# Rebalancing the slot schedule: Q/K stores on one engine, split block reads, later output read-back, reordered vector and tensor work

A Trainium2 kernel in raw Bass, reviewed for correctness before it was run.

## The reference

~~~python
import numpy as np
import jax
import jax.numpy as jnp
def _softmax(x, axis=-1):
    return jax.nn.softmax(x, axis=axis)
def _gelu(x):
    return jax.nn.gelu(x, approximate=True)
def _silu(x):
    return jax.nn.silu(x)
def _sigmoid(x):
    return jax.nn.sigmoid(x)
def _layernorm(x, axis=-1, eps=1e-05):
    m = jnp.mean(x, axis=axis, keepdims=True)
    v = jnp.var(x, axis=axis, keepdims=True)
    return (x - m) / jnp.sqrt(v + eps)
def _scatter_add(tgt, idx, src, axis=0):
    return tgt.at[idx].add(src)
def _segment_sum(src, seg, n):
    return jax.ops.segment_sum(src, seg, n)
kernel_name = 'mk_adj_preln_d1_adj_r2_2ffb13'
def setup_inputs(seed: int=0):
    np.random.seed(seed)
    _w = jnp.asarray
    def _rec_inputs():
        import jax
        import jax.numpy as jnp
        _gk = jax.random.key(seed)
        x = -0.0001538 + 1 * jax.random.normal(jax.random.fold_in(_gk, 1), (64, 128, 384), jnp.float32)
        _a = jax.random.bernoulli(jax.random.fold_in(_gk, 2), 0.125, (64, 128, 128))
        _af = _a.astype(jnp.float32)
        _af = _af * jax.random.uniform(jax.random.fold_in(_gk, 3), (64, 128, 128), jnp.float32, 0.05, 0.999992)
        adj = _af
        return (x, adj)
    x, adj = _rec_inputs()
    def _L0_gnn_setup():
        import jax, jax.numpy as jnp
        import numpy as np
        B, N, D, H = (8, 512, 384, 12)
        HD = D // H
        def _split_heads(x):
            b, n, _ = x.shape
            return x.reshape(b, n, H, HD).transpose(0, 2, 1, 3)
        key = jax.random.key(seed)
        ks = jax.random.split(key, 10)
        input_graph = jax.random.normal(ks[0], (B, N, D), dtype=jnp.float32)
        u = jax.random.uniform(ks[1], (B, N, N), dtype=jnp.float32)
        keep = jax.random.uniform(ks[2], (B, N, N)) < 0.15
        adj = jnp.where(keep, u, 0.0)
        s = 1.0 / np.sqrt(D)
        Wq = jax.random.normal(ks[3], (D, D), dtype=jnp.float32) * s
        bq = jnp.zeros((D,), dtype=jnp.float32)
        Wk = jax.random.normal(ks[4], (D, D), dtype=jnp.float32) * s
        bk = jnp.zeros((D,), dtype=jnp.float32)
        Wv = jax.random.normal(ks[5], (D, D), dtype=jnp.float32) * s
        bv = jnp.zeros((D,), dtype=jnp.float32)
        beta = jnp.asarray(0.1, dtype=jnp.float32)
        return {'input_graph': input_graph, 'adj': adj, 'Wq': Wq, 'bq': bq, 'Wk': Wk, 'bk': bk, 'Wv': Wv, 'bv': bv, 'beta': beta}
    _L0_gnn_all = _L0_gnn_setup()
    _L0_gnn_in = {k: v for k, v in _L0_gnn_all.items() if k in ('Wq', 'bq', 'Wk', 'bk', 'Wv', 'bv', 'beta')}
    del _L0_gnn_all
    return {'x': x, 'adj': adj, 'L0_gnn_Wq': _L0_gnn_in['Wq'], 'L0_gnn_bq': _L0_gnn_in['bq'], 'L0_gnn_Wk': _L0_gnn_in['Wk'], 'L0_gnn_bk': _L0_gnn_in['bk'], 'L0_gnn_Wv': _L0_gnn_in['Wv'], 'L0_gnn_bv': _L0_gnn_in['bv'], 'L0_gnn_beta': _L0_gnn_in['beta']}
def reference(x, adj, L0_gnn_Wq, L0_gnn_bq, L0_gnn_Wk, L0_gnn_bk, L0_gnn_Wv, L0_gnn_bv, L0_gnn_beta):
    import jax
    import jax.numpy as jnp
    def _L0_gnn_ref(input_graph, adj, Wq, bq, Wk, bk, Wv, bv, beta):
        import jax, jax.numpy as jnp
        import numpy as np
        B, N, D, H = (8, 512, 384, 12)
        HD = D // H
        def _split_heads(x):
            b, n, _ = x.shape
            return x.reshape(b, n, H, HD).transpose(0, 2, 1, 3)
        q = _split_heads(input_graph @ Wq + bq)
        k = _split_heads(input_graph @ Wk + bk)
        v = _split_heads(input_graph @ Wv + bv)
        scores = jnp.einsum('bhqd,bhkd->bhqk', q, k) / jnp.sqrt(jnp.asarray(HD, input_graph.dtype))
        adj_e = adj[:, None, :, :]
        scores = scores + beta * adj_e
        scores = jnp.where(adj_e > 0, scores, jnp.asarray(-9000000000000000.0, scores.dtype))
        probs = jax.nn.softmax(scores, axis=-1)
        out = jnp.einsum('bhqk,bhkd->bhqd', probs, v)
        return out.transpose(0, 2, 1, 3).reshape(input_graph.shape[0], input_graph.shape[1], D)
    h = jnp.maximum(_layernorm(x, axis=-1), 0.0)
    x = x + _L0_gnn_ref(h, adj, L0_gnn_Wq, L0_gnn_bq, L0_gnn_Wk, L0_gnn_bk, L0_gnn_Wv, L0_gnn_bv, L0_gnn_beta)
    return x
_drawn_inputs = setup_inputs
def setup_inputs(seed=0):
    import zlib
    import numpy as np
    out = dict(_drawn_inputs(seed))
    spreads = {'L0_gnn_bq': (0.0, 0.8), 'L0_gnn_bk': (0.0, 0.8), 'L0_gnn_bv': (0.0, 0.1)}
    factors = {}
    for name, (base, spread) in spreads.items():
        noise = np.random.default_rng([zlib.crc32(name.encode()), seed]).standard_normal(out[name].shape)
        drawn = base * np.exp(spread * noise) if base else spread * noise
        out[name] = jnp.asarray(drawn.astype(out[name].dtype))
    for name, factor in factors.items():
        out[name] = (out[name] * factor).astype(out[name].dtype)
    return out
~~~

## The kernel before

This version passed the check below.

Parts that the change does not touch are left out, as marked.

~~~python
from contextlib import ExitStack
import concourse.bass as bass
from concourse import mybir
F32 = mybir.dt.float32
F32R = mybir.dt.float32r
ALU = mybir.AluOpType
ACT = mybir.ActivationFunctionType
HEADS = 12
GROUP = 4
EPS = 1e-5
MASKED = -9.0e15
LARGEST = 3.4028234663852886e38
TURN = -1.0
MASK_ORDER = [1, 0, 2, 3]
RING = 8
LOADS = [[0], [1], [2, 3], []]
QK_UNITS = 6
STRETCH_1 = [[(0, 0, 7)], [(1, 4, 9), (2, 0, 2)], [(3, 0, 7)], [(4, 5, 9), (5, 0, 3)]]
STRETCH_2 = [[(0, 7, 9), (1, 0, 4)], [(2, 2, 9)], [(3, 7, 9), (4, 0, 5)], [(5, 3, 9)]]
STORE_1 = [[], [1], [], [4]]
STORE_2 = [[0], [], [3], []]
STORE_0 = [[], [], [2], []]
STORE_V = [[], [], [], [5]]
WARM = [8, 2, 2, 3, 7]
SPLIT_ORDER = [0, 1, 2, 3, 4, 6, 5, 7, 8]
def gnn_attention(nc, x, adj, wq, bq, wk, bk, wv, bv, beta, out):
    B, N, D = x.shape
    HD = D // HEADS
    P = 128
    KC = D // P
    HC = P // HD
    NG = B // GROUP
    SCALE = float(HD) ** -0.5
    assert N == P and D % P == 0 and P % HD == 0 and KC == 3 and HC == 4 and NG == 16
    FIRST_LOOP, LAST_LOOP = 2, NG - 5
    FIRST_F = B - GROUP - 2
    x_v = x.rearrange("(g s) t d -> t g s d", s=GROUP)
    adj_v = adj.rearrange("(g s) q k -> q g s k", s=GROUP)
    with ExitStack() as ctx:
        def sb(name, shape, dt=F32):
            return ctx.enter_context(nc.sbuf_tensor(name, shape, dt))
        def pb(name, shape):
            return ctx.enter_context(nc.psum_tensor(name, shape, F32))
        def sem(name):
            return ctx.enter_context(nc.semaphore(name))
# ... lines 46 to 63 left out
        RUN = 2 * KC * HD
        xhat_blocks = sb("xhat_blocks", [P, 2 * HC * RUN])
        xhat_rows = nc.dram_tensor("xhat_rows", [2, P, HC * RUN], F32, kind="Internal").ap()
# ... lines 67 to 75 left out
        FOUR = HC * HD
        probs_blocks = sb("probs_blocks", [P, HC * FOUR])
        probs_rows = nc.dram_tensor("probs_rows", [2, P, HC * FOUR], F32, kind="Internal").ap()
# ... lines 79 to 85 left out
        SIX = 2 * KC * HD
        out_blocks = sb("out_blocks", [P, HC * SIX])
        out_rows = nc.dram_tensor("out_rows", [2, P, HC * SIX], F32, kind="Internal").ap()
# ... lines 89 to 106 left out
        bn6_ready, stats_ready, eps_added, rstd_ready = sem("bn6_ready"), sem("stats_ready"), sem("eps_added"), sem("rstd_ready")
        xhat_ready, hT_in_psum = sem("xhat_ready"), sem("hT_in_psum")
        rows_written = [sem(f"rows_written{i}") for i in range(2)]
        blocks_moved, hT_ready = [sem(f"blocks_moved{i}") for i in range(2)], sem("hT_ready")
        h_hi_stored, h_lo_stored = sem("h_hi_stored"), sem("h_lo_stored")
        qk_in_psum = sem("qk_in_psum")
        qk_stored_act, qk_stored_dve = sem("qk_stored_act"), sem("qk_stored_dve")
        mask_ready, bias_ready = sem("mask_ready"), sem("bias_ready")
        v_in_psum, v_stored = sem("v_in_psum"), sem("v_stored")
        scores_in_psum, mask_begun = sem("scores_in_psum"), sem("mask_begun")
        masked_one, masked_two, masked = sem("masked_one"), sem("masked_two"), sem("masked")
        probs_ready = [sem(f"probs_ready{m}") for m in range(KC)]
        probs_rows_written, probs_blocks_moved = sem("probs_rows_written"), [sem(f"probs_blocks_moved{i}") for i in range(2)]
# ... lines 120 to 127 left out
        class Slot:
            def __init__(self, i, off, s):
# ... lines 130 to 138 left out
                self.O = 0 <= 4 * (n - 1) + s - 2 < B
                self.F = self.static and n >= NG
                self.L = self.O and not self.E
                self.R = self.E and not self.F
                self.Q = self.A and self.P and not (n == NG - 1 and s == GROUP - 1)
                self.W = self.O and not self.F
                first_f = n == NG and s == 0
                self.moved = [2] * (not self.F and 4 * (n - 1) + s - 4 >= 0) + [2, 1] * first_f
                self.turned = [0] * (self.F and self.O and not self.L)
                self.between = self.A or s == GROUP - 1
                self.scores_first = self.A and self.P and s > 0
                self.par = off % 2
                self.t = self.count(1)
                self.a = self.count(-1)
                self.e = self.a - 1
                self.o = self.a - 2
                if self.static and not self.T:
                    self.t = B
                self.norms, self.stats = [self.count(2)], [self.count(2) + 1]
                if self.static:
# ... lines 159 to 164 left out
                    self.norms, self.stats = [q for q in self.norms if q < B], [q for q in self.stats if q < B]
            def count(self, d):
                return 8 * self.i + (4 * (self.off + d) + self.s)
            def groups(self, d):
                return 2 * self.i + (self.off + d)
            def pairs(self, d):
                return self.i + ((self.off + d) // 2 + 1)
            def units(self, u):
                return 12 * self.i + (QK_UNITS * self.off + u)
            def stored_act(self, u):
                return 10 * self.i + (5 * self.off + max(u + 1, 0))
            def stored_dve(self):
                return 2 * self.i + self.off
            def moved_before(self):
                return 4 * self.i + (2 * (self.off - 1) + (self.s - 1) // 2)
            def ring(self, d, s):
                half, low = (self.off + d) // 2, (self.off + d) % 2
                return ((self.i + half) % (RING // 2)) * (2 * GROUP * D) + (low * GROUP + s) * D
            def written(self, d):
                return 2 * self.i + (self.off - 1 + (self.s - 2 - d) // GROUP)
            def pairs_written(self):
                return 4 * self.i + (2 * (self.off - 1) + (self.s - 2) // 2)
            def place(self, q):
# ... lines 188 to 192 left out
                return (self.par * GROUP + s) % (2 * GROUP), self.ring(2, s) if s < GROUP else self.ring(3, 0)
        def order(q):
            if isinstance(q, int) and 2 <= q // GROUP <= 3:
                return 2 * GROUP + 2 * (q % GROUP) + q // GROUP - 2
# ... lines 197 to 205 left out
        def loads(g):
            return 64 * (g // 2) if g % 2 == 0 else 64 * (g // 2) + 16
        def started(count):
            return not isinstance(count, int) or count > 0
        def blocks_of(tile, s):
# ... lines 211 to 237 left out
        def _(sp):
            def load_first(q):
                sp.dma_start(x_ring[:, q * D:(q + 1) * D], x[q, :, :]).then_inc(x_first[q], 16)
            def load_weights(c, w, first, last, landed):
                sp.dma_start(w_raw[:, :, c * D + first:c * D + last], w.rearrange("(k p) n -> p k n", p=P)[:, :, first:last]).then_inc(landed, 16)
            for q in range(GROUP):
                load_first(q)
# ... lines 245 to 247 left out
            with nc.allow_non_contiguous_dma(reason="bias columns, once"):
                sp.dma_start(bq_raw[:, :], bq.rearrange("(m p) -> p m", p=P)).then_inc(const_loaded, 16)
                sp.dma_start(bk_col[:, :], bk.rearrange("(m p) -> p m", p=P)).then_inc(const_loaded, 16)
            sp.dma_start(bv_rows[:, :], bv.rearrange("(a n) -> a n", a=1).broadcast_to([P, D])).then_inc(const_loaded, 16)
            sp.dma_start(beta_col[:, :], beta.rearrange("(a n) -> a n", a=1).broadcast_to([P, 1])).then_inc(const_loaded, 16)
            load_weights(1, wk, 0, D, w_loaded[1])
            sp.dma_start(x_ring[:, (GROUP + 1) * D:2 * GROUP * D].rearrange("p (s d) -> p s d", s=GROUP - 1), x_v[:, 1, 1:, :]).then_inc(x_loaded[1], 16)
            load_weights(2, wv, 0, D, w_loaded[2])
            def write_rows(pair):
                sp.dma_start(xhat_rows[pair, :, :], xhat_blocks[:, pair * HC * RUN:(pair + 1) * HC * RUN]).then_inc(rows_written[pair], 16)
            def read_blocks(pair):
                at = pair * HC * RUN
                for c in range(HC):
                    came = xhat_rows[pair, :, c * RUN:(c + 1) * RUN].rearrange("(r p) n -> p r n", r=HC)
                    goes = xhat_moved[c * HD:(c + 1) * HD, at:at + HC * RUN].rearrange("p (r n) -> p r n", r=HC)
                    sp.dma_start(goes, came).then_inc(blocks_moved[pair], 16)
            def load_ahead(z):
                if z.T and z.s == 1:
                    if started(z.groups(0)):
                        sp.wait_ge(bias_ready, z.count(0) - 1)
                    sp.dma_start(adj_in[(z.par + 1) % 2][:, :, :],
                                 adj_v[:, bass.ds(z.groups(1), 1), :, :].rearrange("q g s k -> q (g s) k")).then_inc(adj_loaded[(z.par + 1) % 2], 16)
                if not (z.static and z.groups(3) >= NG):
                    if z.s == 0:
                        sp.wait_ge(stats_ready, z.count(1) + 2)
                    for q in LOADS[z.s]:
                        sp.dma_start(x_ring[:, bass.ds(z.ring(3, q), D)],
                                     x_v[:, bass.ds(z.groups(3), 1), q, :].rearrange("t g d -> t (g d)")).then_inc(x_loaded[(z.par + 1) % 2], 16)
            def slot(z):
                if z.R:
                    sp.wait_ge(probs_rows_written, 16 * (z.e + 1))
                    for c in range(HC):
                        came = probs_rows[(z.s - 1) % 2, :, c * FOUR:(c + 1) * FOUR].rearrange("(r p) n -> p r n", r=HC)
                        goes = probs_moved[c * HD:(c + 1) * HD, (z.s - 1) % 2, :].rearrange("p (r n) -> p r n", r=HC)
                        sp.dma_start(goes, came).then_inc(probs_blocks_moved[(z.s - 1) % 2], 16)
                load_ahead(z)
                if not (z.static and not 1 <= z.groups(0) <= NG - 3):
                    if z.s % 2 == 1:
                        sp.wait_ge(xhat_ready, order(z.count(2)) + 1)
                        write_rows(z.s // 2)
                    if z.s == 2:
                        sp.wait_ge(rows_written[0], 16 * z.groups(0))
                        read_blocks(0)
                if z.M and z.s == 0:
                    sp.wait_ge(rows_written[1], 16 * z.groups(-1))
                    read_blocks(1)
                if z.W and z.s % 2 == 1:
                    sp.wait_ge(outT_stored, z.o + 1)
                    sp.dma_start(out_rows[1 - z.s // 2, :, :], out_blocks[:, :]).then_inc(out_rows_written, 16)
                if z.Q:
                    sp.wait_ge(probs_ready[0], z.a + 1)
                    sp.dma_start(probs_rows[z.s % 2, :, :], probs_blocks[:, :]).then_inc(probs_rows_written, 16)
                for d in z.moved + z.turned:
                    sp.wait_ge(y_ready, z.o + 1 - d)
                    place = (z.s - 2 - d) % GROUP
                    sp.dma_start(out[bass.ds(z.o - d, 1), :, :].rearrange("b t d -> t (b d)"), y[:, place, :]).then_inc(out_written[place], 16)
                if z.W and z.s % 2 == 1:
                    sp.wait_ge(out_rows_written, 16 * (z.pairs_written() + 1))
                    for b in range(HC):
                        came = out_rows[1 - z.s // 2, :, b * SIX:(b + 1) * SIX].rearrange("(j p) n -> p j n", j=HC)
                        goes = out_moved[b * HD:(b + 1) * HD, 1 - z.s // 2, :].rearrange("p (j n) -> p j n", j=HC)
                        sp.dma_start(goes, came).then_inc(out_blocks_moved[1 - z.s // 2], 16)
                if z.L:
                    for m in range(KC):
                        sp.wait_ge(third_ready, m + 1)
                        sp.dma_start(out[z.o, :, m * P:(m + 1) * P], y[:, GROUP - 1, m * P:(m + 1) * P]).then_inc(out_written[GROUP - 1], 16)
            slots(sp, slot)
            for place in range(GROUP):
                sp.wait_ge(out_written[place], 16 * (NG if place < GROUP - 1 else NG + KC - 1))
        @block.gpsimd
        def _(pool):
# ... lines 319 to 325 left out
            def deviation(q, s):
                pool.wait_ge(stats_ready, order(q) + 1)
                nc.gpsimd.tensor_tensor(var_eps[:, s:s + 1], meanvar[:, s, 1:2], eps_col[:, :], ALU.add).then_inc(eps_added, 1)
                pool.wait_ge(eps_added, order(q) + 1)
                if not isinstance(q, int):
                    pool.wait_ge(xhat_ready, q - 3)
                elif q >= 2 * GROUP:
                    pool.wait_ge(xhat_ready, order(q - 2 * GROUP) + 1)
                nc.gpsimd.tensor_tensor(rstd[:, s:s + 1], var_eps[:, s:s + 1], minus_half[:, :], ALU.pow).then_inc(rstd_ready, 1)
            def weights_low(part):
                pool.wait_ge(w_hi_ready, SPLIT_ORDER.index(part) + 1)
                ws = slice(part * P, (part + 1) * P)
                nc.gpsimd.tensor_tensor(w_lo[:, :, ws], w_raw[:, :, ws], w_hi[:, :, ws].bitcast(F32), ALU.subtract).then_inc(w_lo_pool, 1)
            def slot(z):
# ... lines 340 to 345 left out
                if z.static and z.P and z.groups(0) == 0 and z.s < GROUP - 1:
                    pool.wait_ge(xhat_ready, z.t + 1)
                    weights_low(KC + z.s)
                for d in z.moved + z.turned:
# ... lines 350 to 352 left out
                    place = back % GROUP
                    nc.gpsimd.tensor_tensor(y[:, place, :], y[:, place, :], x_ring[:, bass.ds(at, D)], ALU.add).then_inc(y_ready, 1)
                for q in z.stats:
                    deviation(q, z.place(q)[0])
            slots(pool, slot)
        @block.scalar
        def _(act):
            split = iter(SPLIT_ORDER)
            def weights_high():
                part = next(split)
                act.wait_ge(w_loaded[part // KC] if part else w_first, 16)
                ws = slice(part * P, (part + 1) * P)
                nc.scalar.copy(w_hi[:, :, ws], w_raw[:, :, ws]).then_inc(w_hi_ready, 1)
# ... lines 366 to 389 left out
            def store_probsT(z, m):
                act.wait_ge(pT_in_psum[m], transposed(z, m))
                if (z.F or m == 1) and started(z.e):
                    act.wait_ge(pv_done, z.e)
                nc.scalar.copy(probsT[:, m, :], pT_bank(z, m)).then_inc(pT_stored[m], 1)
            def store_qk(z, u):
                act.wait_ge(qk_in_psum, z.units(u + 1))
                if started(z.count(-1) - z.s):
                    act.wait_ge(scores_in_psum, z.count(-1) - z.s)
                stored = qk_stored_dve if u == QK_UNITS - 1 else qk_stored_act
                if u < KC:
                    nc.scalar.activation(qk[z.par][:, u, :], G_ps[:, u % 2, :], ACT.Identity, bias=bq_scaled[:, u:u + 1],
                                         scale=TURN * SCALE).then_inc(stored, 1)
                else:
                    nc.scalar.activation(qk[z.par][:, u, :], G_ps[:, u % 2, :], ACT.Identity,
                                         bias=bk_col[:, u - KC:u - KC + 1]).then_inc(stored, 1)
            def high_part(z):
                if z.M:
                    act.wait_ge(hT_ready, z.t - 11)
                else:
                    act.wait_ge(hT_in_psum, z.t + 1)
                if z.A:
# ... lines 412 to 414 left out
            def slot(z):
# ... lines 416 to 432 left out
                        store_probsT(z, 2)
                if z.P:
                    for u in STORE_1[z.s]:
                        store_qk(z, u)
                if z.Q:
                    exponentials_ahead(z)
                if z.E and not z.F:
                    store_probsT(z, 1)
                if z.X and z.P and z.between:
                    high_part(z)
                if z.E and not z.F:
                    store_probsT(z, 2)
                if z.M:
                    high_part(z)
                if z.P:
                    for u in STORE_2[z.s] + STORE_V[z.s] * (z.static and z.groups(0) == 0):
                        store_qk(z, u)
                if z.X and z.P and not z.between:
                    high_part(z)
                if z.static and z.T and not z.P and z.s == 1:
                    weights_high()
                if z.static and z.T and not z.P and z.s == GROUP - 1:
                    weights_high()
                    act.wait_ge(const_loaded, 64)
                    nc.scalar.mul(bq_scaled[:, :], bq_raw[:, :], TURN * SCALE).then_inc(bq_ready, 1)
                    act.wait_ge(bq_ready, 1)
                    weights_high()
                if z.static and z.P and z.groups(0) == 0 and z.s < GROUP - 1:
# ... lines 461 to 465 left out
        def _(dve):
            def weights_low(part):
                dve.wait_ge(w_hi_ready, SPLIT_ORDER.index(part) + 1)
                ws = slice(part * P, (part + 1) * P)
                nc.vector.tensor_tensor(w_lo[:, :, ws], w_raw[:, :, ws], w_hi[:, :, ws].bitcast(F32), ALU.subtract).then_inc(w_lo_dve, 1)
            def moments(q, at, s):
                nc.vector.bn_stats(bn6[:, s, :], x_ring[:, bass.ds(at, D)]).then_inc(bn6_ready, 1)
            def statistics(q, s):
                dve.wait_ge(bn6_ready, 1).then_inc(bn6_ready, -1)
                nc.vector.bn_aggr(meanvar[:, s, :], bn6[:, s, :]).then_inc(stats_ready, 1)
            def normalise(z, q):
                s, at = z.place(q)
                dve.wait_ge(rstd_ready, order(q) + 1)
                if z.X and q >= GROUP:
                    dve.wait_ge(hT_in_psum, q - 3)
# ... lines 481 to 484 left out
                nc.vector.tensor_scalar(goes, came, meanvar[:, s, 0:1],
                                        rstd[:, s:s + 1], ALU.subtract, ALU.mult).then_inc(xhat_ready, 1)
            def transpose_blocks(z):
                if z.s % 2 == 0:
                    dve.wait_ge(blocks_moved[z.s // 2], 16 * HC * z.groups(-1))
                nc.vector.transpose(hT[:, z.s % 2, :].rearrange("p (k r e) -> p r k e", k=KC, r=HC), blocks_of(xhat_moved, z.s)).then_inc(hT_ready, 1)
            def low_part(z):
                hs = slice(z.s * N, (z.s + 1) * N)
                dve.wait_ge(h_hi_stored, z.t + 1)
                nc.vector.scalar_tensor_tensor(out=h_lo[(z.par + 1) % 2][:, :, hs], in0=hT_of(z).rearrange("p (k t) -> p k t", k=KC),
                                               scalar=0.0, in1=h_hi[(z.par + 1) % 2][:, :, hs].bitcast(F32),
                                               op0=ALU.max, op1=ALU.subtract).then_inc(h_lo_stored, 1)
            def mask_terms(z):
                if z.s == 0:
                    dve.wait_ge(adj_loaded[z.par], 16 * z.pairs(0))
                if started(z.count(0)):
                    dve.wait_ge(bias_ready, z.count(0))
                nc.vector.tensor_scalar(mask_term[:, :], adj_in[z.par][:, z.s, :], 0.0, TURN * MASKED, ALU.is_le, ALU.mult).then_inc(mask_ready, 1)
            def mask_bias(z):
                if z.static and z.groups(0) == 0 and z.s == 0:
                    dve.wait_ge(const_loaded, 64)
                    nc.vector.tensor_scalar(beta_turned[:, :], beta_col[:, :], TURN, None, ALU.mult).then_inc(beta_ready, 1)
                    dve.wait_ge(beta_ready, 1)
                dve.wait_ge(mask_ready, z.count(0) + 1)
                nc.vector.scalar_tensor_tensor(out=bias[z.par][:, z.s, :], in0=adj_in[z.par][:, z.s, :], scalar=beta_turned[:, 0:1],
                                               in1=mask_term[:, :], op0=ALU.mult, op1=ALU.add).then_inc(bias_ready, 1)
            def store_qk(z, u):
                dve.wait_ge(qk_in_psum, z.units(u + 1))
                if started(z.count(-1) - z.s):
                    dve.wait_ge(scores_in_psum, z.count(-1) - z.s)
                if u < KC:
                    if z.static and z.groups(0) == 1:
                        dve.wait_ge(bq_ready, 1)
                    nc.vector.tensor_scalar(qk[z.par][:, u, :], G_ps[:, u % 2, :], TURN * SCALE, bq_scaled[:, u:u + 1],
                                            ALU.mult, ALU.add).then_inc(qk_stored_dve, 1)
                else:
                    nc.vector.tensor_scalar(qk[z.par][:, u, :], G_ps[:, u % 2, :], bk_col[:, u - KC:u - KC + 1], None,
                                            ALU.add).then_inc(qk_stored_dve, 1)
            def store_outT(z):
                dve.wait_ge(pv_done, z.o + 1)
                if z.W:
                    if z.s % 2 == 0 and started(z.pairs_written()):
                        dve.wait_ge(out_rows_written, 16 * z.pairs_written())
                    nc.vector.transpose(out_blocks.rearrange("p (b s m d) -> p s m b d", b=HC, s=2, m=KC)[:, z.s % 2, :, :, :],
                                        outT_ps.rearrange("p (m b e) -> p m b e", m=KC, b=HC)).then_inc(outT_stored, 1)
                    return
                if z.o > FIRST_F:
                    dve.wait_ge(out_in_psum, z.o - FIRST_F)
                nc.vector.tensor_copy(outT[:, :], outT_ps).then_inc(outT_stored, 1)
            def reciprocals(z):
                dve.wait_ge(probs_ready[2], z.o + 1)
                if started(z.o - 3):
                    dve.wait_ge(normalised, z.o - 3)
                nc.vector.reciprocal(rinv[:, (z.s - 2) % GROUP, :], rowsum[:, z.s % 2, :]).then_inc(rinv_ready, 1)
            def mask(z):
                a = z.s % 2
                dve.wait_ge(bias_ready, z.a + 1)
                if started(z.a - 1):
                    dve.wait_ge(pT_in_psum[2], z.a - 1)
                dve.wait_ge(scores_in_psum, z.a + 1).then_inc(mask_begun, 1)
                for j, signal in zip(MASK_ORDER, (masked_one, masked_two, None, masked)):
                    for m in range(KC):
                        last = nc.vector.tensor_tensor_reduce(probs[:, a, j, m, :], S_ps[:, j, m * N:(m + 1) * N], bias[(z.par + 1) % 2][:, z.s, :],
                                                              1.0, LARGEST, ALU.add, ALU.min, negmax[:, a, j * KC + m:j * KC + m + 1])
                    if signal is not None:
                        last.then_inc(signal, 1)
            def quotient(z, d):
                dve.wait_ge(rinv_ready, z.o + 1 - d)
                back = z.s - 2 - d
                place = back % GROUP
                if d in z.moved:
                    half = back // 2 % 2
                    dve.wait_ge(out_blocks_moved[half], 16 * HC * (z.written(d) + 1))
                    came = out_moved[:, half, :].rearrange("p (j s n) -> p s j n", j=HC, s=2)[:, z.s % 2 ^ d % 2, :, :].rearrange("p j (m d) -> p j m d", m=KC)
                else:
# ... lines 560 to 563 left out
                nc.vector.tensor_tensor(y[:, place, :].rearrange("p (j m d) -> p j m d", j=HC, m=KC), came,
                                        rinv[:, place, :].rearrange("p (j m) -> p j m", m=KC).unsqueeze(3).broadcast_to([P, HC, KC, HD]),
                                        ALU.mult).then_inc(normalised, 1)
            def add_bv(z):
                dve.wait_ge(v_in_psum, z.a + 1)
                if started(z.a - 1):
                    dve.wait_ge(pv_done, z.a - 1)
                nc.vector.tensor_tensor(v[:, z.s % 2, :], v_ps, bv_rows[:, :], ALU.add).then_inc(v_stored, 1)
            def store_probsT(z, m):
                dve.wait_ge(pT_in_psum[m], transposed(z, m))
                dve.wait_ge(pv_done, z.e)
                nc.vector.tensor_copy(probsT[:, m, :], pT_bank(z, m)).then_inc(pT_stored[m], 1)
            def transpose_probs(z):
                dve.wait_ge(probs_blocks_moved[(z.s - 1) % 2], 64 * (z.moved_before() + 1))
# ... lines 578 to 581 left out
            def last_output(z):
                reciprocals(z)
                dve.wait_ge(out_in_psum, z.o - FIRST_F)
                for m in range(KC - 1):
                    dve.wait_ge(third_pv, m + 1)
                    nc.vector.tensor_copy(outT[:, m * N:(m + 1) * N], outT_last(m)).then_inc(third_outT[m], 1)
                dve.wait_ge(out_written[GROUP - 1], 16 * z.written(0))
                dve.wait_ge(rinv_ready, z.o + 1)
                x_last = x_ring[:, z.place(z.o)[1]:z.place(z.o)[1] + D]
                for m in range(KC):
                    cols, hs = slice(m * P, (m + 1) * P), slice(m * HC, (m + 1) * HC)
                    dve.wait_ge(third_out, m + 1)
                    nc.vector.tensor_tensor(y[:, GROUP - 1, cols].rearrange("p (h d) -> p h d", d=HD), outT_last(m).rearrange("p (h d) -> p h d", d=HD),
                                            rinv[:, GROUP - 1, hs].unsqueeze(2).broadcast_to([P, HC, HD]), ALU.mult).then_inc(third_normalised, 1)
                    dve.wait_ge(third_normalised, m + 1)
                    nc.vector.tensor_tensor(y[:, GROUP - 1, cols], y[:, GROUP - 1, cols], x_last[:, cols], ALU.add).then_inc(third_ready, 1)
            def slot(z):
                if z.static and z.T and not z.P:
# ... lines 600 to 606 left out
                        low_part(z)
                        normalise(z, GROUP - 1)
                        weights_low(0)
                if z.L:
                    last_output(z)
                    return
                if z.F and z.A:
                    mask(z)
                if z.O and not z.F:
                    reciprocals(z)
                if z.scores_first:
                    mask(z)
                if z.O:
                    store_outT(z)
                if z.A and not z.F and not z.scores_first:
                    mask(z)
                if z.M:
                    transpose_blocks(z)
                for q in z.norms[:1]:
                    normalise(z, q)
                if z.F and z.O:
                    reciprocals(z)
                for d in z.moved:
                    quotient(z, d)
                if z.A:
                    add_bv(z)
                if z.R:
                    transpose_probs(z)
                if z.F and z.A:
                    quotient(z, 0)
                    store_probsT(z, 1)
                    store_probsT(z, 2)
                elif z.F:
                    store_probsT(z, 0)
                    store_probsT(z, 1)
# ... lines 642 to 647 left out
                for n, q in enumerate(z.stats):
                    s, at = z.place(q)
                    if z.static and q <= GROUP + 1:
                        dve.wait_ge(x_first[q] if q == GROUP else x_loaded[1], 16)
                    elif z.static and q % GROUP == 0:
                        dve.wait_ge(x_loaded[q // GROUP % 2], loads(q // GROUP))
                    elif not z.static and s % GROUP == 0:
                        dve.wait_ge(x_loaded[(z.par + 1) % 2], 64 * z.i + loads(3 + z.off))
                    moments(q, at, s)
                    if n == 0 and z.P and not first:
# ... lines 658 to 661 left out
                if z.P:
                    if first or not z.stats:
                        mask_terms(z)
                    mask_bias(z)
                if z.T and z.P and not first and (z.E or not z.A):
                    low_part(z)
                for q in z.norms[1:]:
                    normalise(z, q)
                if z.P and not first:
                    for u in STORE_V[z.s]:
                        store_qk(z, u)
                if first and z.s == GROUP - 1:
                    weights_low(8)
            all_slots(slot)
        @block.tensor
        def _(pe):
            pe.wait_ge(ident_ready, 1)
            def terms(par, k, cols, rows):
                hi, lo = h_hi[par], h_lo[par]
                return ((w_hi[:, k, cols], hi[:, k, rows]), (w_lo[:, k, cols], hi[:, k, rows]), (w_hi[:, k, cols], lo[:, k, rows]))
            def project(z, u, first, last):
                pairs = [t for k in range(KC) for t in terms(z.par, k, slice(u * P, (u + 1) * P), slice(0, GROUP * N))]
                if first == 0:
                    if u == 0:
                        pe.wait_ge(h_lo_stored, z.count(1) - z.s)
                    if z.static and z.units(u) == 0:
                        pe.wait_ge(w_lo_dve, 1)
                    elif z.static and z.groups(0) == 0:
                        pe.wait_ge(w_lo_pool, u)
                    if u == 1:
                        if started(z.stored_dve()):
                            pe.wait_ge(qk_stored_dve, z.stored_dve())
                    elif started(z.stored_act(u - 2)):
                        pe.wait_ge(qk_stored_act, z.stored_act(u - 2))
                for n in range(first, last):
                    mm = nc.tensor.matmul(G_ps[:, u % 2, :], pairs[n][0], pairs[n][1], start=(n == 0), stop=(n == len(pairs) - 1))
                if last == len(pairs):
                    mm.then_inc(qk_in_psum, 1)
            def scores(z):
                if started(z.a):
                    pe.wait_ge(masked, z.a)
                    pe.wait_ge(v_stored, z.a)
                if z.X or z.M and z.s == 0:
                    pe.wait_ge(h_lo_stored, z.t)
                if z.s == 0:
                    pe.wait_ge(qk_stored_act, z.stored_act(-2))
                ts = slice(z.s * N, (z.s + 1) * N)
                qk_a = qk[(z.par + 1) % 2]
                for m in range(KC):
                    if z.s == 0 and m == KC - 1:
                        pe.wait_ge(qk_stored_dve, z.stored_dve())
                    for j in range(HC):
                        rs = slice(j * HD, (j + 1) * HD)
                        last = nc.tensor.matmul(S_ps[:, j, m * N:(m + 1) * N], qk_a[rs, m, ts], qk_a[rs, KC + m, ts],
                                                start=True, stop=True, tile_position=(j * HD, 0))
                last.then_inc(scores_in_psum, 1)
            def probs_times_v(z):
                pe.wait_ge(v_stored, z.o + 1)
                if z.F and z.o > FIRST_F:
# ... lines 721 to 729 left out
            def transpose_probs(z, m):
                pe.wait_ge(probs_ready[m], z.e + 1)
                if z.F:
                    last_in_ring = z.e == B - GROUP - 1
                    pe.wait_ge(pT_stored[1 if last_in_ring and m == 0 else m], z.e)
                elif m == 1 and started(z.e):
                    pe.wait_ge(pT_stored[1], z.e)
# ... lines 737 to 755 left out
            def transpose_xhat(z):
                pe.wait_ge(xhat_ready, order(z.t) + 1)
                if z.A:
                    pe.wait_ge(masked_two, z.a + 1)
# ... lines 760 to 763 left out
                last.then_inc(hT_in_psum, 1)
            def warm(count):
                for _ in range(count):
                    nc.tensor.matmul(G_ps[:, 1, 0:P], ident[:, :], ident[:, :], start=True, stop=True)
# ... lines 768 to 780 left out
            def slot(z):
# ... lines 782 to 794 left out
                    return
                if z.X and not z.P:
                    warm(WARM[z.s])
                    transpose_xhat(z)
                    if z.s == GROUP - 1:
                        warm(WARM[GROUP])
                if z.A and z.scores_first:
                    scores(z)
                if z.O:
                    probs_times_v(z)
                if z.A and not z.scores_first:
                    scores(z)
                if z.P:
                    for part in STRETCH_1[z.s]:
                        project(z, *part)
                if z.A:
                    values(z)
                if z.E:
                    transpose_probs(z, 1)
                if z.X and z.P and z.between:
                    transpose_xhat(z)
                if z.E:
                    transpose_probs(z, 2)
                if z.P:
                    for part in STRETCH_2[z.s]:
                        project(z, *part)
                if z.X and z.P and not z.between:
                    transpose_xhat(z)
            slots(pe, slot)
_INS = ['x', 'adj', 'L0_gnn_Wq', 'L0_gnn_bq', 'L0_gnn_Wk', 'L0_gnn_bk', 'L0_gnn_Wv', 'L0_gnn_bv', 'L0_gnn_beta']
def kernel(**inputs):
# ... lines 826 to 831 left out
    for name in _INS:
# ... lines 833 to 836 left out
        args.append(nc.dram_tensor(f"in_{name}_dram", a.shape, _mybir.dt.from_np(a.dtype), kind="ExternalInput").ap())
    out = nc.dram_tensor("out_0_dram", inputs["x"].shape, _mybir.dt.from_np(_np.dtype("float32")), kind="ExternalOutput").ap()
# ... lines 839 to 842 left out
~~~

## The change

The change evens out the work inside each slot of the software pipeline. All six Q/K units are now stored by the scalar engine under one semaphore, `qk_stored`. The block reads of normalised x are spread over two slots, and the read-back of attention-output pairs moves from the odd slot that writes them to the start of the next even slot, so the sync queue does not stall on its own write. The tensor engine issues scores first, then projections, then probs times V, while the vector engine masks early and leaves quotients and moved probabilities to the end of the slot.

~~~diff
--- before.py
+++ after.py
@@ -12,16 +12,17 @@
 LARGEST = 3.4028234663852886e38
 TURN = -1.0
 MASK_ORDER = [1, 0, 2, 3]
 RING = 8
-LOADS = [[0], [1], [2, 3], []]
+LOADS = [[0], [1, 2], [3], []]
+READS = [[0, 1], [2, 3], [0, 1], [2, 3]]
 QK_UNITS = 6
 STRETCH_1 = [[(0, 0, 7)], [(1, 4, 9), (2, 0, 2)], [(3, 0, 7)], [(4, 5, 9), (5, 0, 3)]]
 STRETCH_2 = [[(0, 7, 9), (1, 0, 4)], [(2, 2, 9)], [(3, 7, 9), (4, 0, 5)], [(5, 3, 9)]]
+STORE_0 = [[], [], [2], []]
 STORE_1 = [[], [1], [], [4]]
+STORE_Q = [[], [], [], [5]]
 STORE_2 = [[0], [], [3], []]
-STORE_0 = [[], [], [2], []]
-STORE_V = [[], [], [], [5]]
 WARM = [8, 2, 2, 3, 7]
 SPLIT_ORDER = [0, 1, 2, 3, 4, 6, 5, 7, 8]
 def gnn_attention(nc, x, adj, wq, bq, wk, bk, wv, bv, beta, out):
     B, N, D = x.shape
@@ -109,9 +110,9 @@
         rows_written = [sem(f"rows_written{i}") for i in range(2)]
         blocks_moved, hT_ready = [sem(f"blocks_moved{i}") for i in range(2)], sem("hT_ready")
         h_hi_stored, h_lo_stored = sem("h_hi_stored"), sem("h_lo_stored")
         qk_in_psum = sem("qk_in_psum")
-        qk_stored_act, qk_stored_dve = sem("qk_stored_act"), sem("qk_stored_dve")
+        qk_stored = sem("qk_stored")
         mask_ready, bias_ready = sem("mask_ready"), sem("bias_ready")
         v_in_psum, v_stored = sem("v_in_psum"), sem("v_stored")
         scores_in_psum, mask_begun = sem("scores_in_psum"), sem("mask_begun")
         masked_one, masked_two, masked = sem("masked_one"), sem("masked_two"), sem("masked")
@@ -142,12 +143,13 @@
                 self.R = self.E and not self.F
                 self.Q = self.A and self.P and not (n == NG - 1 and s == GROUP - 1)
                 self.W = self.O and not self.F
                 first_f = n == NG and s == 0
+                self.pairs_before = 4 * (n - 1) + s - 2 > 0
                 self.moved = [2] * (not self.F and 4 * (n - 1) + s - 4 >= 0) + [2, 1] * first_f
                 self.turned = [0] * (self.F and self.O and not self.L)
                 self.between = self.A or s == GROUP - 1
-                self.scores_first = self.A and self.P and s > 0
+                self.closing = self.P and s == GROUP - 1
                 self.par = off % 2
                 self.t = self.count(1)
                 self.a = self.count(-1)
                 self.e = self.a - 1
@@ -170,12 +172,8 @@
             def pairs(self, d):
                 return self.i + ((self.off + d) // 2 + 1)
             def units(self, u):
                 return 12 * self.i + (QK_UNITS * self.off + u)
-            def stored_act(self, u):
-                return 10 * self.i + (5 * self.off + max(u + 1, 0))
-            def stored_dve(self):
-                return 2 * self.i + self.off
             def moved_before(self):
                 return 4 * self.i + (2 * (self.off - 1) + (self.s - 1) // 2)
             def ring(self, d, s):
                 half, low = (self.off + d) // 2, (self.off + d) % 2
@@ -254,11 +252,11 @@
             sp.dma_start(x_ring[:, (GROUP + 1) * D:2 * GROUP * D].rearrange("p (s d) -> p s d", s=GROUP - 1), x_v[:, 1, 1:, :]).then_inc(x_loaded[1], 16)
             load_weights(2, wv, 0, D, w_loaded[2])
             def write_rows(pair):
                 sp.dma_start(xhat_rows[pair, :, :], xhat_blocks[:, pair * HC * RUN:(pair + 1) * HC * RUN]).then_inc(rows_written[pair], 16)
-            def read_blocks(pair):
+            def read_blocks(pair, columns):
                 at = pair * HC * RUN
-                for c in range(HC):
+                for c in columns:
                     came = xhat_rows[pair, :, c * RUN:(c + 1) * RUN].rearrange("(r p) n -> p r n", r=HC)
                     goes = xhat_moved[c * HD:(c + 1) * HD, at:at + HC * RUN].rearrange("p (r n) -> p r n", r=HC)
                     sp.dma_start(goes, came).then_inc(blocks_moved[pair], 16)
             def load_ahead(z):
@@ -279,19 +277,27 @@
                     for c in range(HC):
                         came = probs_rows[(z.s - 1) % 2, :, c * FOUR:(c + 1) * FOUR].rearrange("(r p) n -> p r n", r=HC)
                         goes = probs_moved[c * HD:(c + 1) * HD, (z.s - 1) % 2, :].rearrange("p (r n) -> p r n", r=HC)
                         sp.dma_start(goes, came).then_inc(probs_blocks_moved[(z.s - 1) % 2], 16)
+                if z.W and z.s % 2 == 0 and z.pairs_before or z.F and z.s == 0:
+                    sp.wait_ge(out_rows_written, 16 * z.pairs_written())
+                    for b in range(HC):
+                        came = out_rows[1 - z.s // 2, :, b * SIX:(b + 1) * SIX].rearrange("(j p) n -> p j n", j=HC)
+                        goes = out_moved[b * HD:(b + 1) * HD, 1 - z.s // 2, :].rearrange("p (j n) -> p j n", j=HC)
+                        sp.dma_start(goes, came).then_inc(out_blocks_moved[1 - z.s // 2], 16)
                 load_ahead(z)
-                if not (z.static and not 1 <= z.groups(0) <= NG - 3):
-                    if z.s % 2 == 1:
-                        sp.wait_ge(xhat_ready, order(z.count(2)) + 1)
-                        write_rows(z.s // 2)
-                    if z.s == 2:
-                        sp.wait_ge(rows_written[0], 16 * z.groups(0))
-                        read_blocks(0)
+                xhat_here = not (z.static and not 1 <= z.groups(0) <= NG - 3)
+                if xhat_here and z.s == 2:
+                    sp.wait_ge(rows_written[0], 16 * z.groups(0))
+                if xhat_here and z.s >= 2:
+                    read_blocks(0, READS[z.s])
                 if z.M and z.s == 0:
                     sp.wait_ge(rows_written[1], 16 * z.groups(-1))
-                    read_blocks(1)
+                if z.M and z.s < 2:
+                    read_blocks(1, READS[z.s])
+                if xhat_here and z.s % 2 == 1:
+                    sp.wait_ge(xhat_ready, order(z.count(2)) + 1)
+                    write_rows(z.s // 2)
                 if z.W and z.s % 2 == 1:
                     sp.wait_ge(outT_stored, z.o + 1)
                     sp.dma_start(out_rows[1 - z.s // 2, :, :], out_blocks[:, :]).then_inc(out_rows_written, 16)
                 if z.Q:
@@ -300,14 +306,8 @@
                 for d in z.moved + z.turned:
                     sp.wait_ge(y_ready, z.o + 1 - d)
                     place = (z.s - 2 - d) % GROUP
                     sp.dma_start(out[bass.ds(z.o - d, 1), :, :].rearrange("b t d -> t (b d)"), y[:, place, :]).then_inc(out_written[place], 16)
-                if z.W and z.s % 2 == 1:
-                    sp.wait_ge(out_rows_written, 16 * (z.pairs_written() + 1))
-                    for b in range(HC):
-                        came = out_rows[1 - z.s // 2, :, b * SIX:(b + 1) * SIX].rearrange("(j p) n -> p j n", j=HC)
-                        goes = out_moved[b * HD:(b + 1) * HD, 1 - z.s // 2, :].rearrange("p (j n) -> p j n", j=HC)
-                        sp.dma_start(goes, came).then_inc(out_blocks_moved[1 - z.s // 2], 16)
                 if z.L:
                     for m in range(KC):
                         sp.wait_ge(third_ready, m + 1)
                         sp.dma_start(out[z.o, :, m * P:(m + 1) * P], y[:, GROUP - 1, m * P:(m + 1) * P]).then_inc(out_written[GROUP - 1], 16)
@@ -395,15 +395,14 @@
             def store_qk(z, u):
                 act.wait_ge(qk_in_psum, z.units(u + 1))
                 if started(z.count(-1) - z.s):
                     act.wait_ge(scores_in_psum, z.count(-1) - z.s)
-                stored = qk_stored_dve if u == QK_UNITS - 1 else qk_stored_act
                 if u < KC:
                     nc.scalar.activation(qk[z.par][:, u, :], G_ps[:, u % 2, :], ACT.Identity, bias=bq_scaled[:, u:u + 1],
-                                         scale=TURN * SCALE).then_inc(stored, 1)
+                                         scale=TURN * SCALE).then_inc(qk_stored, 1)
                 else:
                     nc.scalar.activation(qk[z.par][:, u, :], G_ps[:, u % 2, :], ACT.Identity,
-                                         bias=bk_col[:, u - KC:u - KC + 1]).then_inc(stored, 1)
+                                         bias=bk_col[:, u - KC:u - KC + 1]).then_inc(qk_stored, 1)
             def high_part(z):
                 if z.M:
                     act.wait_ge(hT_ready, z.t - 11)
                 else:
@@ -435,18 +434,21 @@
                     for u in STORE_1[z.s]:
                         store_qk(z, u)
                 if z.Q:
                     exponentials_ahead(z)
+                if z.M:
+                    high_part(z)
+                if z.P:
+                    for u in STORE_Q[z.s]:
+                        store_qk(z, u)
                 if z.E and not z.F:
                     store_probsT(z, 1)
                 if z.X and z.P and z.between:
                     high_part(z)
                 if z.E and not z.F:
                     store_probsT(z, 2)
-                if z.M:
-                    high_part(z)
                 if z.P:
-                    for u in STORE_2[z.s] + STORE_V[z.s] * (z.static and z.groups(0) == 0):
+                    for u in STORE_2[z.s]:
                         store_qk(z, u)
                 if z.X and z.P and not z.between:
                     high_part(z)
                 if z.static and z.T and not z.P and z.s == 1:
@@ -507,20 +509,8 @@
                     dve.wait_ge(beta_ready, 1)
                 dve.wait_ge(mask_ready, z.count(0) + 1)
                 nc.vector.scalar_tensor_tensor(out=bias[z.par][:, z.s, :], in0=adj_in[z.par][:, z.s, :], scalar=beta_turned[:, 0:1],
                                                in1=mask_term[:, :], op0=ALU.mult, op1=ALU.add).then_inc(bias_ready, 1)
-            def store_qk(z, u):
-                dve.wait_ge(qk_in_psum, z.units(u + 1))
-                if started(z.count(-1) - z.s):
-                    dve.wait_ge(scores_in_psum, z.count(-1) - z.s)
-                if u < KC:
-                    if z.static and z.groups(0) == 1:
-                        dve.wait_ge(bq_ready, 1)
-                    nc.vector.tensor_scalar(qk[z.par][:, u, :], G_ps[:, u % 2, :], TURN * SCALE, bq_scaled[:, u:u + 1],
-                                            ALU.mult, ALU.add).then_inc(qk_stored_dve, 1)
-                else:
-                    nc.vector.tensor_scalar(qk[z.par][:, u, :], G_ps[:, u % 2, :], bk_col[:, u - KC:u - KC + 1], None,
-                                            ALU.add).then_inc(qk_stored_dve, 1)
             def store_outT(z):
                 dve.wait_ge(pv_done, z.o + 1)
                 if z.W:
                     if z.s % 2 == 0 and started(z.pairs_written()):
@@ -609,30 +599,25 @@
                         weights_low(0)
                 if z.L:
                     last_output(z)
                     return
-                if z.F and z.A:
-                    mask(z)
                 if z.O and not z.F:
                     reciprocals(z)
-                if z.scores_first:
+                if z.A:
                     mask(z)
                 if z.O:
                     store_outT(z)
-                if z.A and not z.F and not z.scores_first:
-                    mask(z)
                 if z.M:
                     transpose_blocks(z)
                 for q in z.norms[:1]:
                     normalise(z, q)
                 if z.F and z.O:
                     reciprocals(z)
-                for d in z.moved:
-                    quotient(z, d)
-                if z.A:
+                if z.F:
+                    for d in z.moved:
+                        quotient(z, d)
+                if z.A and not z.closing:
                     add_bv(z)
-                if z.R:
-                    transpose_probs(z)
                 if z.F and z.A:
                     quotient(z, 0)
                     store_probsT(z, 1)
                     store_probsT(z, 2)
@@ -666,11 +651,15 @@
                 if z.T and z.P and not first and (z.E or not z.A):
                     low_part(z)
                 for q in z.norms[1:]:
                     normalise(z, q)
-                if z.P and not first:
-                    for u in STORE_V[z.s]:
-                        store_qk(z, u)
+                if z.A and z.closing:
+                    add_bv(z)
+                if not z.F:
+                    for d in z.moved:
+                        quotient(z, d)
+                if z.R:
+                    transpose_probs(z)
                 if first and z.s == GROUP - 1:
                     weights_low(8)
             all_slots(slot)
         @block.tensor
@@ -687,13 +676,10 @@
                     if z.static and z.units(u) == 0:
                         pe.wait_ge(w_lo_dve, 1)
                     elif z.static and z.groups(0) == 0:
                         pe.wait_ge(w_lo_pool, u)
-                    if u == 1:
-                        if started(z.stored_dve()):
-                            pe.wait_ge(qk_stored_dve, z.stored_dve())
-                    elif started(z.stored_act(u - 2)):
-                        pe.wait_ge(qk_stored_act, z.stored_act(u - 2))
+                    if started(z.units(u - 1)):
+                        pe.wait_ge(qk_stored, z.units(u - 1))
                 for n in range(first, last):
                     mm = nc.tensor.matmul(G_ps[:, u % 2, :], pairs[n][0], pairs[n][1], start=(n == 0), stop=(n == len(pairs) - 1))
                 if last == len(pairs):
                     mm.then_inc(qk_in_psum, 1)
@@ -703,14 +689,12 @@
                     pe.wait_ge(v_stored, z.a)
                 if z.X or z.M and z.s == 0:
                     pe.wait_ge(h_lo_stored, z.t)
                 if z.s == 0:
-                    pe.wait_ge(qk_stored_act, z.stored_act(-2))
+                    pe.wait_ge(qk_stored, z.units(0))
                 ts = slice(z.s * N, (z.s + 1) * N)
                 qk_a = qk[(z.par + 1) % 2]
                 for m in range(KC):
-                    if z.s == 0 and m == KC - 1:
-                        pe.wait_ge(qk_stored_dve, z.stored_dve())
                     for j in range(HC):
                         rs = slice(j * HD, (j + 1) * HD)
                         last = nc.tensor.matmul(S_ps[:, j, m * N:(m + 1) * N], qk_a[rs, m, ts], qk_a[rs, KC + m, ts],
                                                 start=True, stop=True, tile_position=(j * HD, 0))
@@ -797,16 +781,17 @@
                     warm(WARM[z.s])
                     transpose_xhat(z)
                     if z.s == GROUP - 1:
                         warm(WARM[GROUP])
-                if z.A and z.scores_first:
-                    scores(z)
-                if z.O:
-                    probs_times_v(z)
-                if z.A and not z.scores_first:
+                if z.A:
                     scores(z)
                 if z.P:
                     for part in STRETCH_1[z.s]:
+                        project(z, *part)
+                if z.O:
+                    probs_times_v(z)
+                if z.closing:
+                    for part in STRETCH_2[z.s]:
                         project(z, *part)
                 if z.A:
                     values(z)
                 if z.E:
@@ -814,9 +799,9 @@
                 if z.X and z.P and z.between:
                     transpose_xhat(z)
                 if z.E:
                     transpose_probs(z, 2)
-                if z.P:
+                if z.P and not z.closing:
                     for part in STRETCH_2[z.s]:
                         project(z, *part)
                 if z.X and z.P and not z.between:
                     transpose_xhat(z)
~~~

## The check

The check is the build for the chip, then a run in the instruction-level simulator with its race detector on. The run must end, and the outputs must be finite and agree with the reference within bounds. The ways it can end:

A. it passes
B. a data race: two accesses to the same memory (SBUF, PSUM or DRAM) that nothing orders, a PSUM bank conflict among them
C. a semaphore race: a wait that different increments can meet, or an increment or clear that is not ordered with a wait and can change what the wait sees
D. deadlock or hang: instructions wait on each other for ever, whether the build finds the cycle, the simulator stops, or the run times out
E. NaN or inf turns up in an output or on the way
F. wrong values: finite, but they differ from the reference by more than the check allows
G. a read of memory that was never written or still holds another tile's data, or an access out of bounds
H. the build refuses the kernel: no space, an operand or instruction that the hardware rules do not allow, or a check of the builder such as low-precision accumulation
I. the chip stops the program with an error

## The review, before the run

**Output pairs through `out_rows` and `out_moved` (least trust).** The writer is unchanged. At odd s it sends `out_rows[1 - z.s // 2, :, :]`, so s=1 writes half 1 and s=3 writes half 0.

The reader now runs at even s, but it keeps the expression `1 - z.s // 2`. That gives half 1 at s=0 and half 0 at s=2. The newest pair at s=0 comes from s=3 of the previous group and lies in half 0. At s=2 it comes from s=1 and lies in half 1. The halves are therefore swapped for source, destination and semaphore alike.

The first use, group n=2:
- Images 0 and 1 are written at (1,3) into `out_rows[0]`.
- At (2,0) `pairs_before` is 4+0-2 = 2 > 0. The sync engine waits for `out_rows_written` at 16·1, which is met.
- It then reads `out_rows[1]`, which nothing has written, and raises `out_blocks_moved[1]` by 64.
- The vector engine at (2,0) runs `quotient(z, 2)`. Here back = -4, so half = -2 % 2 = 0, and `written(2)` = 1-1 = 0. It waits for `out_blocks_moved[0]` at 64.
- `out_blocks_moved[0]` first rises at sync slot (2,2), because (1,2) is excluded by 0 > 0.
- The sync engine cannot reach (2,2). Later in (2,0), `z.moved` is [2], so it executes `sp.wait_ge(y_ready, z.o + 1 - d)` = 1. Pool raises `y_ready` only when it adds x to the quotient the vector engine has not produced.

This is a closed cycle: vector waits for sync, sync for pool, pool for vector.

The totals agree. Half 0 rises at s=2 for n=2..15, which is 14 times. The quotients at (16,0) ask for 64·15. With `z.s // 2`, half 0 would rise 15 times and half 1 14 times, exactly as needed.

The stray DMA at (2,0) copies unwritten DRAM into `out_moved[1]`. No compute instruction reads that half before the stall. A simulator that checks DMA sources could object there first.

**`qk_stored`.** ACT stores 0 | 1 | 2,3 | 4,5 over the four slots, in unit order, assuming the omitted slot lines issue `STORE_0` first. `project` waits for `units(u - 1)`, so unit u-2 has left the shared G bank. Unit 0 waits for unit 4 of the previous group, and unit 1 for unit 5. `scores` at s=0 waits for `units(0)` = 6n, all of the previous group. Safe.

**The closing slot.** PE finishes (5,3,9) before `values`, and ACT stores unit 5 before `store_probsT(z, 1)`. Vector `add_bv` follows `low_part`, and the next `scores` waits for `v_stored`. No cycle appears. At n=0, s=3, ACT likewise stores unit 5 before `high_part`, matching PE.

**Split `read_blocks`.** Pair 0 is read at (n,2) and (n,3), and `transpose_blocks` at (n+1,0) waits for 64·n. Pair 1 is read at (n+1,0) and (n+1,1), and is awaited at (n+1,2). The next `write_rows` of each pair follows an `xhat_ready` that the vector engine raises after those transposes. Counts and reuse hold.

**`LOADS`.** Four loads per group still add 64. The ring holds eight groups, and the loads for n+3 replace group n-5. Image 2 loading one slot earlier is safe.

**Scores before probs times V; mask before `store_outT`.** Both engines moved together. The mask needs only this slot's scores, earlier transposes and the bias made in the previous group. `store_outT` needs `pv_done`, which PE raises without that store.

**Late `transpose_probs` and `quotient`.** The moved probabilities are used by the next slot's `probs_times_v`, so the end of the slot is early enough. The late quotient is sound in itself; its wait names the half that the sync engine does not fill.

**Shapes, dtypes, numerics.** The moved code keeps its access patterns. Unit 5's bias add moves from vector to ACT with the same formula.

Chances: A 2, B 3, C 1, D 71, E 8, F 2, G 12, H 1, I 0.

Forecast: D

## The result

The version produced NaN or inf.

~~~text
NonfiniteError: out_rows has 24576 nan elements, 100%
~~~

## The repair

A later version passed the same check. Against the failing version:

~~~diff
--- before.py
+++ after.py
@@ -139,18 +139,19 @@
                 self.E = 0 <= 4 * (n - 1) + s - 1 < B
                 self.O = 0 <= 4 * (n - 1) + s - 2 < B
                 self.F = self.static and n >= NG
                 self.L = self.O and not self.E
                 self.R = self.E and not self.F
                 self.Q = self.A and self.P and not (n == NG - 1 and s == GROUP - 1)
                 self.W = self.O and not self.F
                 first_f = n == NG and s == 0
                 self.pairs_before = 4 * (n - 1) + s - 2 > 0
+                self.first_f = first_f
                 self.moved = [2] * (not self.F and 4 * (n - 1) + s - 4 >= 0) + [2, 1] * first_f
                 self.turned = [0] * (self.F and self.O and not self.L)
                 self.between = self.A or s == GROUP - 1
                 self.closing = self.P and s == GROUP - 1
                 self.par = off % 2
                 self.t = self.count(1)
                 self.a = self.count(-1)
                 self.e = self.a - 1
                 self.o = self.a - 2
@@ -272,24 +273,24 @@
                         sp.dma_start(x_ring[:, bass.ds(z.ring(3, q), D)],
                                      x_v[:, bass.ds(z.groups(3), 1), q, :].rearrange("t g d -> t (g d)")).then_inc(x_loaded[(z.par + 1) % 2], 16)
             def slot(z):
                 if z.R:
                     sp.wait_ge(probs_rows_written, 16 * (z.e + 1))
                     for c in range(HC):
                         came = probs_rows[(z.s - 1) % 2, :, c * FOUR:(c + 1) * FOUR].rearrange("(r p) n -> p r n", r=HC)
                         goes = probs_moved[c * HD:(c + 1) * HD, (z.s - 1) % 2, :].rearrange("p (r n) -> p r n", r=HC)
                         sp.dma_start(goes, came).then_inc(probs_blocks_moved[(z.s - 1) % 2], 16)
-                if z.W and z.s % 2 == 0 and z.pairs_before or z.F and z.s == 0:
+                if z.W and z.s % 2 == 0 and z.pairs_before or z.first_f:
                     sp.wait_ge(out_rows_written, 16 * z.pairs_written())
                     for b in range(HC):
-                        came = out_rows[1 - z.s // 2, :, b * SIX:(b + 1) * SIX].rearrange("(j p) n -> p j n", j=HC)
-                        goes = out_moved[b * HD:(b + 1) * HD, 1 - z.s // 2, :].rearrange("p (j n) -> p j n", j=HC)
-                        sp.dma_start(goes, came).then_inc(out_blocks_moved[1 - z.s // 2], 16)
+                        came = out_rows[z.s // 2, :, b * SIX:(b + 1) * SIX].rearrange("(j p) n -> p j n", j=HC)
+                        goes = out_moved[b * HD:(b + 1) * HD, z.s // 2, :].rearrange("p (j n) -> p j n", j=HC)
+                        sp.dma_start(goes, came).then_inc(out_blocks_moved[z.s // 2], 16)
                 load_ahead(z)
                 xhat_here = not (z.static and not 1 <= z.groups(0) <= NG - 3)
                 if xhat_here and z.s == 2:
                     sp.wait_ge(rows_written[0], 16 * z.groups(0))
                 if xhat_here and z.s >= 2:
                     read_blocks(0, READS[z.s])
                 if z.M and z.s == 0:
                     sp.wait_ge(rows_written[1], 16 * z.groups(-1))
                 if z.M and z.s < 2:
~~~

## Which parts matter

Each of these was run through the same check:

- only the part of the repair at lines 148 to 148 (from `self.moved = [2] * (not self.F and 4 * (n - 1) + s - 4 >= 0) + [2, 1] `) of the failing version: produced NaN or inf, as before

## Why

**The fault.** The change moved the read-back of output pairs from the odd slot that wrote them to the next even slot, but kept the half index `1 - z.s // 2`. At s=1 and s=3 the writer's `sp.dma_start(out_rows[1 - z.s // 2, :, :], out_blocks[:, :])` fills halves 1 and 0. The reader now runs at s=0 and s=2, where the same expression gives halves 1 and 0. The pair just written is in half 0 at s=0 and in half 1 at s=2. Source, destination and semaphore of the read are all swapped.

**How the message comes about.**
- The first pair is written at group n=1, s=3, into `out_rows[0]`.
- At (1,2) `pairs_before` is 0 > 0, so nothing is read.
- At (2,0) it is 2 > 0. `pairs_written()` is 2·1 - 1 = 1, so the wait for 16 is met by the first pair.
- The loop then reads `out_rows[1]`, which is first written at (2,1), later in the sync engine's own order.

The simulator fills unwritten memory with NaN. Each of the four reads takes 128 rows of SIX = 2·3·32 = 192 columns, which is 24576 elements. That is the count in the message, at 100%. One DMA source was therefore wholly unwritten. The message does not say which of the four it was.

**What would have followed (not run).** The cycle in the review stands after this point. In sync slot (2,0) the read-back comes first, then the wait on `y_ready` for the moved quotient. The raise of `out_blocks_moved[0]` comes only in sync slot (2,2). The vector engine's quotient at (2,0) waits for that raise before pool can raise `y_ready`. The nonfinite check stops the run before any of this matters.

**The repair.** By the code, the three lines that now use `z.s // 2` remove the reported error. Half 0 is read at s=0 after the s=3 write, and half 1 at s=2 after the s=1 write. They also raise the semaphore that `quotient` waits on. This is a cure: the data read is the pair the quotient needs. Half 0 is written 15 times (n=1..15) and read 15 times (n=2..16). Half 1 is written and read 14 times.

The condition `z.F and z.s == 0` becomes `z.first_f`, which addresses a second fault. Images 62 and 63 leave at n=17, so slot (17,0) also has F set and s=0. There `pairs_written()` is 2·16 - 1 = 31, so the sync engine would wait for 496. Pairs are written only while W holds, 29 in all, which reaches 464. By this count the index lines alone would leave the sync engine waiting for ever at (17,0). No run shows this, because the NaN comes first.

The added line `self.first_f = first_f` only carries a flag for the new condition. Run alone it gave NaN or inf as before. No run shows the index lines or the condition by themselves, so the need for the condition rests on the count.

The other parts of the change are the same in the version that passed: the single `qk_stored`, the split `read_blocks`, the `LOADS` and the new order on the vector and tensor engines.

## On a chip

It would do harm. By the code the same semaphore cycle would close at (2,0) on a chip, so the kernel would hang; the Trainium skill's "Debugging Trainium Hangs" lists unsatisfiable semaphore waits as a cause of hangs. What the unwritten DRAM half would hold there is not shown, and neither effect was run on a chip.

## The review in hindsight

The review named the cause exactly, the swapped half in the moved read-back, and chose another letter. The deciding step was the list for (2,0): "It then reads `out_rows[1]`, which nothing has written".

The slip was in the weighing. "No compute instruction reads that half before the stall" is true, but the failure needs no compute read. The DMA is itself a read, and it stands before the `y_ready` wait in the sync engine's slot. Its source is NaN in this simulator, so the unwritten read stops the run before the cycle can close. The review noted that the simulator "could object there first" yet gave E 8 against D 71.

It also missed a second fault. "With `z.s // 2`, half 0 would rise 15 times and half 1 14 times, exactly as needed" takes the drain read to happen once. The condition `z.F and z.s == 0` also holds at (17,0), where the wait asks for 16·31 against 29 pairs written. Evaluating the condition at each drain slot would have shown it.

## What to carry to other kernels

When a block moves to another slot, re-evaluate every expression in it that depends on the slot number, and compare the buffer half with the one the writer fills at its own slot. Check also that the guard picks exactly the slots meant, by counting the wait against the total increments in the drain slots. When one fault could show in several ways, place the effects in program order: here the simulator stopped at a DMA that read unwritten memory, before the deadlock further along could be reported.
